# A change to a kernel

A Trainium2 kernel in raw Bass. Each change is traced through the code before it is run; then its result is given, and at the end why.

## The inputs

From the reference program:

~~~python
kernel_name = 'mk_cond_seq_d1_seqx_r2_440f1b'
~~~

The reference program's inputs, by name, type and shape:

~~~text
x: float32 [8, 512, 576]
cond_1152: float32 [8, 576]
L0_cond_qkv_w: float32 [576, 1728]
L0_cond_qkv_b: float32 [1728]
L0_cond_out_w: float32 [576, 576]
L0_cond_out_b: float32 [576]
L0_cond_w1: float32 [576, 2304]
L0_cond_b1: float32 [2304]
L0_cond_w2: float32 [2304, 576]
L0_cond_b2: float32 [576]
L0_cond_ada_w: float32 [576, 3456]
L0_cond_ada_b: float32 [3456]
~~~

## The kernel

This version passes the check below. Parts that the changes do not touch are left out, as marked.

~~~python
import concourse.bass as bass
from concourse import mybir
F32 = mybir.dt.float32
F32R = mybir.dt.float32r
ACT = mybir.ActivationFunctionType
ALU = mybir.AluOpType
AX_X = mybir.AxisListType.X
B, T, D = 8, 512, 576
H, HD = 16, 36
E = 4 * D
P = 128
EPS = 1e-6
NT = T // P
NK = 5
TAIL = D - 4 * P
DP = NK * P
NQ = 4
HQ = H // NQ
NC = 2 * D // P
QW = HQ * HD
UN = 2 * H
VW = 2 * HD + 1
MW = HD + 2
HALF = D // 2
NJ = E // P
YA = 256
YB = D - YA
T_BANK = (1, 0, 1, 0, 0)
SCALE = float(HD) ** -0.5
RAW = E
# ... lines 31 to 40 left out
def slot_writes(b, c):
    return b * 16 * (5 - c % 2) + 16 * (c // 2) + 16
class Layout:
    def __init__(self, nc, base):
        self.nc, self.at = nc, base
    def tile(self, name, shape, dtype=F32):
        n = 4
        for s in shape[1:]:
            n *= s
        t = self.nc.alloc_sbuf_tensor_at(name, shape, dtype, offset=self.at)
        self.at += (n + 31) // 32 * 32
        return t
def f32(ap):
    return ap.bitcast(F32)
# ... lines 55 to 58 left out
        for k, unit in enumerate((8, 8, 9, 10, 11)):
# ... lines 60 to 63 left out
        for c, unit in enumerate((13, 15, 18, 21, 24, 27, 30)):
            jobs[unit].append(("P", c))
        for t, unit in enumerate((19, 22, 25, 28)):
# ... lines 67 to 73 left out
PROLOGUE = ([("T", k) for k in range(NK)] + [("P", c) for c in range(NC - 1)]
            + [("V", 0, t) for t in range(NT)] + [("V", 1, 0), ("V", 1, 1), ("M", 0)])
JOBS = {True: unit_jobs(True), False: unit_jobs(False)}
N_BODY = len(in_order(JOBS[True]))
# ... lines 78 to 83 stand in the diff
    def full(self, job):
        return self.first + self.jobs.index(job) + 1
    def before(self, job):
        earlier = [j for j in self.jobs[:self.jobs.index(job)] if self.bank(j) == self.bank(job)]
        return earlier[-1] if earlier else None
    def bank(self, job):
# ... lines 90 to 92 left out
def conditioned_block(nc, x, cond_t, wqk, bqk, wv, bv, wo, bo, w1, b1, w2, b2, ada_w, ada_b, out):
    base = (nc.sbuf_base + 63) // 64 * 64
    lay = Layout(nc, base)
    sem = nc.alloc_semaphore
    mods = nc.dram_tensor("mods", [6, B, D], F32, kind="Internal").ap()
    qk_scr = nc.dram_tensor("qk_scr", [B, 2, 2 * D, T], F32, kind="Internal").ap()
    x1 = nc.dram_tensor("x1", [B, T, D], F32, kind="Internal").ap()
    bias_o = nc.dram_tensor("bias_o", [D], F32, kind="Internal").ap()
    ident = lay.tile("ident", [P, P])
    stats = lay.tile("stats", [P, NT, 2, 6])
    moments = lay.tile("moments", [P, NT, 2])
# ... lines 104 to 110 stand in the diff
    bqk_sb = lay.tile("bqk_sb", [P, NC])
# ... lines 112 to 143 stand in the diff
    a_end = lay.at
    lay.at = e_at
    e_f = lay.tile("e_f", [P, 2, 2 * T])
# ... lines 147 to 183 stand in the diff
    scs = nc.alloc_psum_tensor("scs", [P, 2, 512], F32)
    y_pair = pv
    y_own = [sct[:, 0, :], sct[:, 1, :], scs[:, 0, :], scs[:, 1, :]]
    def at_psum(t, part):
        return scs[:, t % 2, :] if part == 0 else pv[t % 2][:, 0:P]
# ... lines 189 to 195 stand in the diff
    s_mod_row = sem("s_mod_row")
    s_mod_out = [sem(f"s_mod_out{i}") for i in range(2)]
# ... lines 198 to 202 left out
    mm_full = sem("mm_full")
    xn_in = sem("xn_in")
    xr_in = sem("xr_in")
    modt_in = sem("modt_in")
    m2_in = sem("m2_in")
    c2_done = sem("c2_done")
    chain = sem("chain")
    scaled = sem("scaled")
    var_done = sem("var_done")
    rstd_done = sem("rstd_done")
    xhat_done = sem("xhat_done")
# ... lines 214 to 218 left out
    dense_out = [sem(f"dense_out{i}") for i in range(2)]
# ... lines 220 to 227 left out
    sct_full = sem("sct_full")
# ... lines 229 to 240 left out
    yb_done = sem("yb_done")
    r_add = sem("r_add")
    x1_out = sem("x1_out")
# ... lines 244 to 250 stand in the diff
        src = mods[section:section + 2, b, :]
        for n in range(2):
            eng.dma_start(modt[:, n, 0:4], src[n, 0:4 * P].rearrange("(k p) -> p k", p=P)).then_inc(done, 16)
        tail = src[:, 4 * P:D].rearrange("s (p o) -> p s o", o=1)
        eng.dma_start(modt[0:TAIL, :, 4:5], tail).then_inc(done, 16)
        eng.dma_start(modt[TAIL:P, :, 4:5], tail).then_inc(done, 16)
    def load_rows(eng, dst, src, done):
        eng.dma_start(dst[:, 0:4, :], src[0:4 * P, :].rearrange("(k p) n -> p k n", p=P)).then_inc(done, 16)
# ... lines 259 to 265 left out
    def _(sp):
# ... lines 267 to 270 left out
        def load_stack(b, q, half, units=None):
# ... lines 272 to 279 left out
            for dst, first, parts in ((qs[par], 0, (0, 1, 0)), (ks[par], QW, (0, 0, 1))):
                at = 2 * QW * q + first + 2 * half * HD
# ... lines 282 to 285 left out
        def load_neg(count, q):
            sp.wait_ge(neg_done, count)
            for n in range(2):
                sp.dma_start(f32(qs[q % 2][3 * HD + n:3 * HD + n + 1, :, :]), f32(negmax[:, n, :])
                             ).then_inc(rows_in[q % 2], 16)
# ... lines 291 to 296 stand in the diff
        load_rows(sp, cond_sb, cond_t, s_small)
# ... lines 298 to 303 stand in the diff
        load_rows(sp, raw[0], ada_w[:, 0:D], s_ada[0])
        load_rows(sp, raw[1], ada_w[:, D:2 * D], s_ada[1])
        load_x(0, xn_in)
# ... lines 307 to 340 left out
        def body(b, has_next):
            if has_next:
                sp.wait_ge(x1_out, b * 64 + 16)
                load_x(b + 1, xn_in)
# ... lines 345 to 350 stand in the diff
            if has_next:
                sp.wait_ge(mm_full, body_uses(b, has_next).full(("T", NK - 1)))
            sp.wait_ge(x1_out, b * 64 + 16)
# ... lines 354 to 359 stand in the diff
            load_neg(b * NQ + 3, 2)
            if has_next:
                write_chunk(b + 1, 1)
            load_stack(b, 3, 1, b * UN + 8)
            if has_next:
# ... lines 365 to 370 stand in the diff
                write_chunk(b + 1, 4)
                write_chunk(b + 1, 5)
                load_stack(b + 1, 1, 0, b * UN + 24)
                load_neg(b * NQ + 5, 0)
# ... lines 375 to 380 stand in the diff
        with sp.Fori(0, B - 1) as b:
            body(b, True)
        body(B - 1, False)
# ... lines 384 to 426 stand in the diff
    @block.gpsimd
    def _(pool):
        def inverse_deviation(count, var_sem, done):
            pool.wait_ge(var_sem, NT * count)
            pool.tensor_tensor(rstd[:, :], moments[:, :, 1], eps_half[:, 0, :], ALU.add).then_inc(done, 1)
            pool.wait_ge(done, 2 * count - 1)
            pool.tensor_tensor(rstd[:, :], rstd[:, :], eps_half[:, 1, :], ALU.pow).then_inc(done, 1)
# ... lines 434 to 459 left out
        pool.memset(f32(v_sb[:, :, :, VW - 1:VW]), 1.0).then_inc(s_const, 1)
        pool.sem_inc(r_add, 1)
        def body(b, has_next):
            for h in range(H):
                pool.wait_ge(pvhi_done, b * H + h + 1)
                pool.tensor_tensor(pv_lo[:, h % 2, :], pv_f[:, h % 2, :], f32(pv_hi[:, h % 2, :]), ALU.subtract
# ... lines 466 to 471 stand in the diff
                    pool.wait_ge(c2_done, b * (NT + 1) + 1)
                    pool.wait_ge(xr_in, b * 64 + 64)
                if H // 2 + 2 <= h < H // 2 + 2 + NT:
                    t = h - H // 2 - 2
                    pool.tensor_tensor(xt[:, t, 0:D], xt[:, t, 0:D], c2_sb[:, :], ALU.add).then_inc(c2_done, 1)
            for t in range(NT):
                if t == 0:
                    pool.wait_ge(c2_done, b * (NT + 1) + NT + 1)
                pool.wait_ge(yb_done, b * 2 * NT + 2 * t + 3)
                pool.tensor_tensor(xt[:, t, 0:D], xt[:, t, 0:D], resid_tmp[:, :], ALU.add).then_inc(r_add, 1)
        with pool.Fori(0, B - 1) as b:
            body(b, True)
        body(B - 1, False)
# ... lines 485 to 501 stand in the diff
    def _(act):
        def chunk_hi(b, c, uses):
            act.wait_ge(mm_full, uses.full(("P", c)))
            act.wait_ge(dense_out[c % 2], slot_writes(b, c))
            act.activation(dense[:, c % 2, 0, :], mm[uses.bank(("P", c))][:, :], ACT.Identity,
                           bias=bqk_sb[:, c:c + 1]).then_inc(p_hi, 1)
# ... lines 508 to 513 left out
        def modulate(b, k, uses):
            act.wait_ge(mm_full, uses.full(("T", k)))
            if k == 0:
                act.wait_ge(modt_in, b * 64 + 64)
            if k >= 2:
                act.wait_ge(y_done, b * NK + k - 1)
            act.activation(y_tmp[:, k % 2, :], mm[uses.bank(("T", k))][:, :], ACT.Identity,
# ... lines 521 to 527 stand in the diff
            act.activation(dst[:, :, col:col + D], raw[2 + n % 2][:, :, :], ACT.Copy).then_inc(s_w_hi, 1)
        act.wait_ge(s_const, 9)
        act.activation(merge[:, :], merge_f[:, :], ACT.Copy).then_inc(s_const, 1)
# ... lines 531 to 537 left out
        act.wait_ge(mm_full, pro.full(("M", 0)))
        act.activation(negmax[:, 0, :], mm[pro.bank(("M", 0))][0:HQ, :], ACT.Copy).then_inc(neg_hi, 1)
        act.sem_inc(sct_free, 1)
        def head_out(b, h):
            act.wait_ge(pv_done, b * UN + 2 * h + 4)
            if h >= 2:
# ... lines 544 to 549 stand in the diff
                n = b * UN + unit
                act.wait_ge(sct_full, n + 2)
                act.wait_ge(pv_done, n + 1)
                act.activation(e_f[:, unit % 2, :].rearrange("p (k t) -> p k t", k=2), sct[:, :, :],
                               ACT.Exp, scale=SCALE).then_inc(sct_free, 1)
# ... lines 555 to 562 left out
                act.activation(e_hi[:, unit % 2, :], e_f[:, unit % 2, :], ACT.Copy).then_inc(ehi_done, 1)
                for job in JOBS[has_next][unit]:
                    if job[0] == "P":
                        chunk_hi(p_batch(uses, job[1]), job[1], uses)
                    elif job[0] == "V":
                        v_high(job[1], job[2], uses)
                    elif job[0] == "T":
# ... lines 570 to 579 stand in the diff
                for n, (lo, hi) in enumerate(((0, 4), (4, 5))):
                    act.wait_ge(x_full, b * 2 * NT + 2 * t + n + 1)
                    if t >= 2 and n == 0:
                        act.wait_ge(mm_full, uses.full(("Y", t - 2, 1)))
                    act.activation(at_hi[:, t % 2, lo:hi, :], at_psum(t, n).rearrange("p (k t) -> p k t", t=P),
                                   ACT.Copy).then_inc(at_hi_done, 1)
        with act.Fori(0, B - 1) as b:
            body(b, True)
        body(B - 1, False)
# ... lines 589 to 615 stand in the diff
                if j >= 2:
                    act.wait_ge(s["m2_done"], b * NJ + j - 1)
                act.activation(g_f[:, j % 2, :], mm[(j + 1) % 2][:, :], ACT.Gelu_apprx_tanh,
# ... lines 619 to 632 stand in the diff
    def _(dve):
        def moments_of(b, tile_in, in_sem, ch, done, t):
            if t == 0:
                dve.wait_ge(in_sem, b * 64 + 64)
            dve.bn_stats(stats[:, t, 0, :], tile_in[:, t, 0:HALF]).then_inc(ch, 1)
            dve.bn_stats(stats[:, t, 1, :], tile_in[:, t, HALF:D]).then_inc(ch, 1)
            dve.wait_ge(ch, b * 3 * NT + 3 * t + 2)
            dve.sem_inc(ch, 1)
            dve.bn_aggr(moments[:, t, :], stats[:, t, :, :]).then_inc(done, 1)
        def normalise(b, tile, rs, sc, done, t):
            if t == 0:
                dve.wait_ge(rs, b * 2 + 2)
            dve.tensor_scalar(tile[:, t, 0:D], tile[:, t, 0:D], moments[:, t, 0:1], rstd[:, t:t + 1],
                              ALU.subtract, ALU.mult).then_inc(sc, 1)
            dve.wait_ge(sc, b * NT + t + 1)
            dve.tensor_copy(tile[:, t, D:DP], tile[:, t, 4 * P:D]).then_inc(done, 1)
# ... lines 649 to 652 left out
        def chunk_low(b, c, uses):
            dve.wait_ge(p_hi, b * NC + c + 1)
            bank = uses.bank(("P", c))
            dve.scalar_tensor_tensor(dense[:, c % 2, 1, :], mm[bank][:, :], bqk_sb[:, c:c + 1],
                                     f32(dense[:, c % 2, 0, :]), ALU.add, ALU.subtract).then_inc(p_done, 1)
        def v_low(half, t, uses):
            dve.wait_ge(vhi_done, v_count(uses, half, t) + 1)
            heads = slice(half * H // 2, (half + 1) * H // 2)
            dve.tensor_tensor(v_sb[:, t, heads, HD:2 * HD],
                              mm[uses.bank(("V", half, t))][:, 0:HALF].rearrange("p (h d) -> p h d", d=HD),
                              f32(v_sb[:, t, heads, 0:HD]), ALU.subtract).then_inc(v_done, 1)
# ... lines 664 to 729 left out
        def norm(b, h):
            dve.wait_ge(o_full, b * H + h + 1)
            src = pv[h % 2][:, 0:NT * 64].rearrange("p (t c) -> p t c", c=64)
            dve.reciprocal(rden[:, h % 4, :, :], src[:, :, HD:HD + 1]).then_inc(rden_done, 1)
# ... lines 734 to 739 stand in the diff
                q, u = divmod(unit, 8)
                n = b * UN + unit
                tiles = SCORE_TILES.get(u, ()) if q < 3 or has_next else ()
# ... lines 743 to 763 left out
                if has_next:
                    for t in {2: (0,), 3: (1,), 4: (2,), 5: (3,)}.get(unit, ()):
# ... lines 766 to 779 stand in the diff
                    dve.tensor_tensor(at_lo[:, t % 2, lo:hi, :], at_psum(t, n).rearrange("p (k t) -> p k t", t=P),
                                      f32(at_hi[:, t % 2, lo:hi, :]), ALU.subtract).then_inc(at_done, 1)
            def times_m2(t):
                for half in range(2):
                    bank = uses.bank(("Y", t, half))
                    cols = slice(half * HALF, (half + 1) * HALF)
                    dve.wait_ge(mm_full, uses.full(("Y", t, half)))
# ... lines 787 to 802 left out
        body(B - 1, False)
        dve.wait_ge(yb_done, 2 * NT * B + 1)
        dve.sem_inc(a_over, 1)
# ... lines 806 to 841 stand in the diff
                dve.wait_ge(s["c5_done"], b * (NT + 1) + NT + 1)
            dve.wait_ge(s["o_add"], b * NT + t + 1)
            pair = y_pair[t // 2][:, YA * (t % 2):YA * (t % 2) + YA]
            dve.tensor_tensor(y_out[:, 0:YA], pair, m5_sb[:, 0:YA], ALU.mult).then_inc(s["yo_done"], 1)
            dve.tensor_tensor(y_out[:, YA:D], y_own[t][:, 0:YB], m5_sb[:, YA:D], ALU.mult
                              ).then_inc(s["yo_done"], 1)
            dve.wait_ge(s["yo_done"], b * 2 * NT + 2 * t + 3)
            dve.tensor_tensor(xr[:, t, :], xr[:, t, :], y_out[:, :], ALU.add).then_inc(s["o_add"], 1)
# ... lines 850 to 859 stand in the diff
            add_sums(b, 0)
            add_sums(b, 1)
            if has_next:
# ... lines 863 to 871 stand in the diff
    def _(pe):
        def bank_free(uses, job):
            b, last = uses.b, uses.before(job)
            if last is None:
                if uses.jobs is not PROLOGUE:
                    pe.wait_ge(yb_done, b * 2 * NT + 1)
# ... lines 878 to 890 left out
        def split_product(acc, w_hi, w_lo, y_h, y_l, chunks=range(NK), before=None):
            for k in chunks:
# ... lines 893 to 895 left out
                for n, (w, y) in enumerate(terms):
                    last = pe.matmul(acc, w(k), y(k), start=(k == 0 and n == 0), stop=(k == NK - 1 and n == 1))
            return last
        def project(b, c, uses, part=None):
            job = ("P", c)
            if part != 1:
                bank_free(uses, job)
                if c == 0:
                    pe.wait_ge(y_done, b * NK + NK)
            cols = slice(c * P, (c + 1) * P)
            last = split_product(mm[uses.bank(job)][:, :], lambda k: wqk_hi[:, k, cols],
                                 lambda k: wqk_lo[:, k, cols], lambda k: y_hi[:, k, :],
                                 lambda k: y_lo[:, k, :], (range(NK), range(2), range(2, NK))[
                                     0 if part is None else part + 1])
            if part != 0:
                last.then_inc(mm_full, 1)
        def project_v(half, t, uses):
            job = ("V", half, t)
            bank = uses.bank(job)
            bank_free(uses, job)
            cols = slice(half * HALF, (half + 1) * HALF)
            toks = slice(t * P, (t + 1) * P)
            acc = mm[bank][:, 0:HALF]
            n = 0
            for k in range(NK - 1):
                for lhs, rhs in ((y_hi, wv_hi), (y_hi, wv_lo), (y_lo, wv_hi)):
                    pe.matmul(acc, lhs[:, k, toks], rhs[:, k, cols], start=(n == 0), stop=False)
                    n += 1
            pe.matmul(acc, y_hi[:, 4, toks], wv_hi[:, 4, cols], start=False, stop=False)
            pe.matmul(acc, y_lo[:, 4, toks], wv_hi[:, 4, cols], start=False, stop=True).then_inc(mm_full, 1)
# ... lines 926 to 993 left out
        def product(b, unit):
            h, pair = divmod(unit, 2)
# ... lines 996 to 998 left out
            for kk in range(2):
                for part, e in enumerate((e_hi, e_lo)):
                    last = pe.matmul(pv[h % 2][0:VW, :], v_sb[:, 2 * pair + kk, h, :],
# ... lines 1002 to 1004 left out
            last.then_inc(pv_done, 1)
        def merge_head(b, h):
            pe.wait_ge(pvlo_done, b * H + h + 1)
            for t in range(NT):
                for n, part in enumerate((pv_hi, pv_lo)):
# ... lines 1010 to 1015 stand in the diff
                q, u = divmod(unit, 8)
# ... lines 1017 to 1027 left out
                for kk in range(2):
                    kt = 2 * (unit % 2) + kk
                    last = pe.matmul(sct[:, kk, :], ks[par][:, h % HQ, kt * P:(kt + 1) * P],
# ... lines 1031 to 1054 left out
                for job in JOBS[has_next].get(unit + 1, ()):
                    if job[0] == "P":
                        project(p_batch(uses, job[1]), job[1], uses, 0)
                for tile in tiles[1:2]:
                    scores(sn + tile, nq, tile)
                if unit >= 1:
# ... lines 1061 to 1073 stand in the diff
                        pe.wait_ge(at_done, b * 2 * NT + 2 * (t - 2) + n + 1)
                    for m, k in enumerate(chunks):
                        last = pe.transpose(at_psum(t, n)[:, m * P:(m + 1) * P], attn[:, t, k * P:(k + 1) * P],
                                            ident[:, :])
                    last.then_inc(x_full, 1)
            def output(t):
                pe.wait_ge(at_done, b * 2 * NT + 2 * t + 2)
                for half in range(2):
                    job = ("Y", t, half)
                    bank = uses.bank(job)
# ... lines 1084 to 1092 left out
                    pe.matmul(acc, at_lo[:, t % 2, 4, :], wo_hi[:, 4, cols], start=False, stop=True
                              ).then_inc(mm_full, 1)
            pe.wait_ge(o_done, b * (H + 1) + H + 1)
            transpose_attn(0)
# ... lines 1097 to 1102 stand in the diff
                    transpose_attn(t + 2)
        with pe.Fori(0, B - 1) as b:
            body(b, True)
        body(B - 1, False)
# ... lines 1107 to 1124 stand in the diff
                pe.wait_ge(s["ztmp_done"], b * NK + (3, 5)[j])
            else:
                pe.wait_ge(s["g_done"], b * NJ + j)
            cols = slice(j * P, (j + 1) * P)
            split_product(mm[bank][:, :], lambda k: w1_hi[:, k, cols], lambda k: w1_lo[:, k, cols],
                          lambda k: z_hi[:, k, :], lambda k: z_lo[:, k, :],
                          before=(lambda k: pe.wait_ge(s["z_done"], b * NK + k + 1)) if j == 0 else None
# ... lines 1132 to 1147 stand in the diff
            up(b, 0)
            for j in range(1, NJ):
                up(b, j)
                if j < NJ - 1:
                    down(b, j - 1)
            if has_next:
                transpose_b(b + 1, 0)
                transpose_b(b + 1, 1)
            down(b, NJ - 2)
            if has_next:
                transpose_b(b + 1, 2)
                transpose_b(b + 1, 3)
# ... lines 1160 to 1168 stand in the diff
    slow.__exit__(None, None, None)
def kernel(**inputs):
# ... lines 1171 to 1186 left out
    for name, v in laid.items():
        v = _np.ascontiguousarray(v)
        arrays[f"in_{name}"] = v
        args.append(nc.dram_tensor(f"in_{name}", v.shape, _mybir.dt.from_np(v.dtype), kind="ExternalInput").ap())
    args.append(nc.dram_tensor("out_x", (B, T, D), F32, kind="ExternalOutput").ap())
# ... lines 1192 to 1194 left out
~~~

## The check

Each version is built for the chip and then run in the instruction-level simulator with its race detector on. The run must end, and the outputs must be finite and agree with the reference within bounds. A version can fail by a data race, a semaphore race, a deadlock, NaN or inf, wrong values, a read of memory that it has not written, or a refusal by the build. The simulator fills memory that was never written with NaN and refuses most reads of bytes that still belong to an earlier tile.

## Change 1, to the kernel above

~~~diff
--- before.py
+++ after.py
@@ -78,6 +78,8 @@
 assert N_BODY % 2 == 0
 SCORE_TILES = {0: (0, 1), 1: (2, 3, 4), 2: (5, 6, 7), 3: (8, 9, 10), 4: (11, 12, 13), 5: (14, 15)}
 N_SCORE = HQ * NT
+PIECE_UNITS = (7, 15, 22, 25, 28)
+PIECE_CHUNKS = (1, 5, 9, 13)
 class Uses:
     def __init__(self, first, jobs, b=0):
         self.first, self.jobs, self.b = first, jobs, b
@@ -104,7 +106,8 @@
     rstd = lay.tile("rstd", [P, NT])
     eps_half = lay.tile("eps_half", [P, 2, NT])
     modt = lay.tile("modt", [P, 2, NK])
-    phase_base = lay.at
+    b1_sb = lay.tile("b1_sb", [P, NJ])
+    small_at = lay.at
     nident = lay.tile("nident", [P, P])
     merge_f = lay.tile("merge_f", [VW, MW])
     merge = lay.tile("merge", [VW, MW], F32R)
@@ -112,32 +115,35 @@
     rowmax = lay.tile("rowmax", [P, NT, H])
     rden = lay.tile("rden", [P, 4, NT, 1])
     negmax = lay.tile("negmax", [HQ, 2, T], F32R)
+    small_end = weights_at = lay.at
     wqk_hi = lay.tile("wqk_hi", [P, NK, 2 * D], F32R)
     wqk_lo = lay.tile("wqk_lo", [P, NK - 1, 2 * D], F32R)
     wv_hi = lay.tile("wv_hi", [P, NK, D], F32R)
     wv_lo = lay.tile("wv_lo", [P, NK - 1, D], F32R)
-    wo_hi = lay.tile("wo_hi", [P, NK, D], F32R)
-    wo_lo = lay.tile("wo_lo", [P, NK - 1, D], F32R)
     y_hi = lay.tile("y_hi", [P, NK, T], F32R)
     y_lo = lay.tile("y_lo", [P, NK, T], F32R)
     y_tmp = lay.tile("y_tmp", [P, 2, T])
     dense = lay.tile("dense", [P, 2, 2, T], F32R)
+    v_at = lay.at
+    v_sb = lay.tile("v_sb", [P, NT, H, VW], F32R)
+    v_end = lay.at
+    wo_hi = lay.tile("wo_hi", [P, NK, D], F32R)
+    wo_lo = lay.tile("wo_lo", [P, NK - 1, D], F32R)
+    attn = lay.tile("attn", [P, NT, DP])
     xt = lay.tile("xt", [P, NT, DP])
-    attn = lay.tile("attn", [P, NT, DP])
     resid_tmp = lay.tile("resid_tmp", [P, D])
     c2_sb = lay.tile("c2_sb", [P, D])
     m2_sb = lay.tile("m2_sb", [P, D])
     pv_hi = lay.tile("pv_hi", [VW, 2, T], F32R)
     pv_at = lay.at
     pv_lo = lay.tile("pv_lo", [VW, 2, T], F32R)
-    pv_end = lay.at
+    stacks_at = lay.at
     lay.at = pv_at
     pv_f = lay.tile("pv_f", [VW, 2, T])
-    assert lay.at == pv_end
-    shared = lay.at
-    qs = [lay.tile(f"qs{i}", [3 * HD + 2, HQ, T], F32R) for i in range(2)]
-    ks = [lay.tile(f"ks{i}", [3 * HD + 2, HQ, T], F32R) for i in range(2)]
-    v_sb = lay.tile("v_sb", [P, NT, H, VW], F32R)
+    qs, ks = [], []
+    for i in range(2):
+        qs.append(lay.tile(f"qs{i}", [3 * HD + 2, HQ, T], F32R))
+        ks.append(lay.tile(f"ks{i}", [3 * HD + 2, HQ, T], F32R))
     e_at = lay.at
     e_lo = lay.tile("e_lo", [P, 2, 2 * T], F32R)
     e_hi = lay.tile("e_hi", [P, 2, 2 * T], F32R)
@@ -147,37 +153,52 @@
     lay.at = e_at
     at_hi = lay.tile("at_hi", [P, 2, NK, P], F32R)
     at_lo = lay.tile("at_lo", [P, 2, NK, P], F32R)
-    lay.at = shared
+    at_end = lay.at
+    lay.at = stacks_at
     raw = [lay.tile(f"raw{i}", [P, NK, D]) for i in range(4)]
     cond_sb = lay.tile("cond_sb", [P, NK, B])
     cond_e = lay.tile("cond_e", [P, NK, B])
     cond_s = lay.tile("cond_s", [P, NK, B])
-    mod_row = lay.tile("mod_row", [B, 2, D])
-    adab_sb = lay.tile("adab_sb", [B, 6, D])
     bv_sb = lay.tile("bv_sb", [P, NK])
     bo_row = lay.tile("bo_row", [1, D])
     assert lay.at <= a_end <= nc.sbuf_usable_end, (lay.at, a_end)
-    lay.at = phase_base
+    lay.at = v_at
+    mod_row = lay.tile("mod_row", [B, 2, D])
+    adab_sb = lay.tile("adab_sb", [B, 6, D])
+    assert lay.at <= v_end
+    lay.at = weights_at
     w1_hi = lay.tile("w1_hi", [P, NK, E], F32R)
     w1_lo = lay.tile("w1_lo", [P, NK - 1, E], F32R)
-    w2_hi = lay.tile("w2_hi", [P, NJ, D], F32R)
-    w2_lo = lay.tile("w2_lo", [P, NJ, D], F32R)
-    b1_sb = lay.tile("b1_sb", [P, NJ])
-    m5_sb = lay.tile("m5_sb", [P, D])
+    raw_at = lay.at
+    raw_b = lay.tile("raw_b", [P, RAW])
     c5_sb = lay.tile("c5_sb", [P, D])
-    raw_at = lay.at
+    assert lay.at <= v_at
+    lay.at = raw_at
+    xr = lay.tile("xr", [P, NT, D])
+    lay.at = v_at
+    w2_pieces = [lay.tile(f"w2_piece{m}", [P, 4, 2, D], F32R) for m in range(NJ // 4)]
+    assert w2_pieces and lay.at <= stacks_at
+    lay.at = stacks_at
+    xn = lay.tile("xn", [P, NT, DP])
+    assert lay.at <= stacks_at + (e_at - stacks_at) // 2
     z_hi = lay.tile("z_hi", [P, NK, T], F32R)
     z_lo = lay.tile("z_lo", [P, NK, T], F32R)
-    g_f = lay.tile("g_f", [P, 2, T])
+    assert lay.at <= e_at
     h_hi = lay.tile("h_hi", [P, 2, T], F32R)
     h_lo = lay.tile("h_lo", [P, 2, T], F32R)
-    xn = lay.tile("xn", [P, NT, DP])
-    xr = lay.tile("xr", [P, NT, D])
-    y_out = lay.tile("y_out", [P, D])
-    b_end = lay.at
-    lay.at = raw_at
-    raw2 = [lay.tile(f"raw2_{i}", [P, RAW]) for i in range(3)]
-    assert lay.at <= b_end <= nc.sbuf_usable_end, b_end
+    w2_last = [lay.tile(f"w2_last{i}", [P, D], F32R) for i in range(2)]
+    assert lay.at >= at_end
+    g_f = lay.tile("g_f", [P, 2, T])
+    w2_last.append(lay.tile("w2_last2", [P, D], F32R))
+    assert lay.at <= nc.sbuf_usable_end
+    lay.at = small_at
+    m5_sb = lay.tile("m5_sb", [P, D])
+    w2_last.append(lay.tile("w2_last3", [P, D], F32R))
+    assert lay.at <= small_end
+    y_out = c5_sb
+    def w2_part(j, part):
+        m, i = divmod(j, 4)
+        return w2_pieces[m][:, i, part, :] if m < len(w2_pieces) else w2_last[2 * i + part][:, :]
     mm = [nc.alloc_psum_tensor(f"mm{i}", [P, 512], F32) for i in range(2)]
     pv = [nc.alloc_psum_tensor(f"pv{i}", [P, 512], F32) for i in range(2)]
     sct = nc.alloc_psum_tensor("sct", [P, 2, 512], F32)
@@ -189,7 +210,6 @@
     s_const = sem("s_const")
     s_small = sem("s_small")
     s_ada = [sem(f"s_ada{i}") for i in range(2)]
-    s_raw = sem("s_raw")
     s_rawk = [sem(f"s_rawk{i}") for i in range(4)]
     s_cond = sem("s_cond")
     s_mod_full = sem("s_mod_full")
@@ -244,7 +264,7 @@
     sp_steps = sem("sp_steps")
     a_over = sem("a_over")
     sems_b = {n: sem("b_" + n) for n in (
-        "small w_hi w_lo mm_full xn_in xr_in modt_in m5_in chain var_done rstd_done c5_done"
+        "raw w_hi w_lo mm_full xn_in xr_in modt_in m5_in chain var_done rstd_done c5_done"
         " scaled xhat_done ztmp_done zhi_done z_done g_done hhi_done h_done m2_done yo_done"
         " o_add out").split()}
     def gather_mod(eng, section, b, done):
@@ -291,6 +311,25 @@
         def load_x(b, done):
             for t in range(NT):
                 sp.dma_start(xt[:, t, 0:D], x[b, t * P:(t + 1) * P, :]).then_inc(done, 16)
+        def load_piece(n):
+            if n > 0:
+                sp.wait_ge(sems_b["w_hi"], n)
+                sp.wait_ge(sems_b["w_lo"], n)
+            raw_in = sems_b["raw"]
+            if n < 4:
+                sp.dma_start(raw_b[:, :], w1[n * P:(n + 1) * P, :]).then_inc(raw_in, 16)
+            elif n == 4:
+                sp.dma_start(raw_b[0:TAIL, :], w1[4 * P:D, :]).then_inc(raw_in, 16)
+                sp.dma_start(raw_b[TAIL:P, :], w1[4 * P:D, :]).then_inc(raw_in, 16)
+            else:
+                j = 4 * (n - 5)
+                m = min(4, NJ - j)
+                sp.dma_start(raw_b[:, 0:m * D].rearrange("p (j n) -> p j n", n=D),
+                             w2[j * P:(j + m) * P, :].rearrange("(j p) n -> p j n", p=P)).then_inc(raw_in, 16)
+        def load_x1(b):
+            for t in range(NT):
+                sp.dma_start(xn[:, t, 0:D], x1[b, t * P:(t + 1) * P, :]).then_inc(sems_b["xn_in"], 16)
+            gather_mod(sp, 3, b, sems_b["modt_in"])
         for s in dense_out:
             sp.sem_inc(s, 16)
         sp.sem_inc(x1_out, 16)
@@ -298,6 +337,7 @@
         for s in range(6):
             sp.dma_start(adab_sb[:, s, :], ada_b[s * D:(s + 1) * D].partition_broadcast(B)).then_inc(s_small, 16)
         sp.dma_start(bqk_sb[:, :], bqk).then_inc(s_small, 16)
+        sp.dma_start(b1_sb[:, :], b1).then_inc(s_small, 16)
         sp.dma_start(bv_sb[:, 0:4], bv[0:4 * P].rearrange("(k p) -> p k", p=P)).then_inc(s_small, 16)
         sp.dma_start(bv_sb[0:TAIL, 4:5], bv[4 * P:D].rearrange("(p o) -> p o", o=1)).then_inc(s_small, 16)
         sp.dma_start(bo_row[:, :], bo.rearrange("(o n) -> o n", o=1)).then_inc(s_small, 16)
@@ -345,6 +385,10 @@
                 sp.wait_ge(y_done, b * NK + NK)
                 gather_mod(sp, 0, b + 1, modt_in)
             write_chunk(b, NC - 1)
+            if not has_next:
+                for i in range(2):
+                    sp.wait_ge(dense_out[i], slot_writes(b, NC - 1 - i) + 16)
+                load_piece(0)
             load_stack(b, 2, 0, b * UN)
             load_neg(b * NQ + 2, 1)
             load_stack(b, 2, 1, b * UN)
@@ -354,6 +398,8 @@
             load_x(b, xr_in)
             sp.dma_start(m2_sb[:, :], mods[2, b].partition_broadcast(P)).then_inc(m2_in, 16)
             sp.dma_start(c2_sb[:, :], bias_o.partition_broadcast(P)).then_inc(m2_in, 16)
+            if not has_next:
+                load_piece(1)
             load_stack(b, 3, 0, b * UN + 8)
             if has_next:
                 write_chunk(b + 1, 0)
@@ -365,6 +411,8 @@
                 write_chunk(b + 1, 2)
                 load_stack(b + 1, 0, 0, b * UN + 16)
                 write_chunk(b + 1, 3)
+            else:
+                load_piece(2)
             load_neg(b * NQ + 4, 3)
             if has_next:
                 load_stack(b + 1, 0, 1, b * UN + 16)
@@ -375,6 +423,12 @@
                 write_chunk(b + 1, 6)
                 load_stack(b + 1, 1, 1, b * UN + 24)
                 write_chunk(b + 1, 7)
+            else:
+                load_piece(3)
+                sp.wait_ge(sct_full, b * UN + 24 + 1)
+                load_x1(0)
+                for n in range(4, 7):
+                    load_piece(n)
             for t in range(NT):
                 sp.wait_ge(r_add, b * NT + t + 2)
                 sp.dma_start(x1[b, t * P:(t + 1) * P, :], xt[:, t, 0:D]).then_inc(x1_out, 16)
@@ -384,43 +438,27 @@
         sp.wait_ge(x1_out, 64 * B + 16)
         s = sems_b
         sp.wait_ge(a_over, 4)
-        sp.dma_start(b1_sb[:, :], b1).then_inc(s["small"], 16)
-        for n in range(10):
-            if n >= 3:
-                sp.wait_ge(s["w_hi"], n - 2)
-                sp.wait_ge(s["w_lo"], n - 2)
-            slot, done = raw2[n % 3], s_rawk[n % 3]
-            if n < 4:
-                sp.dma_start(slot[:, :], w1[n * P:(n + 1) * P, :]).then_inc(done, 16)
-            elif n == 4:
-                sp.dma_start(slot[0:TAIL, :], w1[4 * P:D, :]).then_inc(done, 16)
-                sp.dma_start(slot[TAIL:P, :], w1[4 * P:D, :]).then_inc(done, 16)
-            else:
-                j = 4 * (n - 5)
-                m = min(4, NJ - j)
-                sp.dma_start(slot[:, 0:m * D].rearrange("p (j n) -> p j n", n=D),
-                             w2[j * P:(j + m) * P, :].rearrange("(j p) n -> p j n", p=P)).then_inc(done, 16)
+        sp.wait_ge(s["z_done"], NK)
+        load_x1(1)
+        for n in range(7, 10):
+            load_piece(n)
         sp.wait_ge(s["w_hi"], 10)
         sp.wait_ge(s["w_lo"], 10)
-        def load_x1(b):
-            for t in range(NT):
-                sp.dma_start(xn[:, t, 0:D], x1[b, t * P:(t + 1) * P, :]).then_inc(s["xn_in"], 16)
-            gather_mod(sp, 3, b, s["modt_in"])
-        load_x1(0)
         def body_b(b, has_next):
             sp.wait_ge(s["out"], b * 64 + 16)
             sp.dma_start(m5_sb[:, :], mods[5, b].partition_broadcast(P)).then_inc(s["m5_in"], 16)
             sp.dma_start(c5_sb[:, :], b2.partition_broadcast(P)).then_inc(s["m5_in"], 16)
             for t in range(NT):
                 sp.dma_start(xr[:, t, :], x1[b, t * P:(t + 1) * P, :]).then_inc(s["xr_in"], 16)
-            if has_next:
+            if has_next and not (isinstance(b, int) and b == 0):
                 sp.wait_ge(s["z_done"], b * NK + NK)
                 load_x1(b + 1)
             for t in range(NT):
                 sp.wait_ge(s["o_add"], b * NT + t + 2)
                 sp.dma_start(out[b, t * P:(t + 1) * P, :], xr[:, t, :]).then_inc(s["out"], 16)
         sp.sem_inc(s["out"], 16)
-        with sp.Fori(0, B - 1) as b:
+        body_b(0, True)
+        with sp.Fori(1, B - 1) as b:
             body_b(b, True)
         body_b(B - 1, False)
         sp.wait_ge(s["out"], 64 * B + 16)
@@ -466,6 +504,8 @@
                                    ).then_inc(pvlo_done, 1)
                 if h == 1 and has_next:
                     inverse_deviation(b + 2, var_done, rstd_done)
+                if h == 13 and not has_next:
+                    inverse_deviation(1, sems_b["var_done"], sems_b["rstd_done"])
                 if h == H // 2 + 2:
                     pool.wait_ge(m2_in, b * 32 + 32)
                     pool.tensor_tensor(c2_sb[:, :], c2_sb[:, :], m2_sb[:, :], ALU.mult).then_inc(c2_done, 1)
@@ -485,17 +525,17 @@
         pool.wait_ge(r_add, NT * B + 1)
         pool.sem_inc(a_over, 1)
         s = sems_b
-        inverse_deviation(1, s["var_done"], s["rstd_done"])
         def body_b(b, has_next):
+            if has_next:
+                inverse_deviation(b + 2, s["var_done"], s["rstd_done"])
             pool.wait_ge(s["m5_in"], b * 32 + 32)
             pool.tensor_tensor(c5_sb[:, :], c5_sb[:, :], m5_sb[:, :], ALU.mult).then_inc(s["c5_done"], 1)
             pool.wait_ge(s["c5_done"], b * (NT + 1) + 1)
             pool.wait_ge(s["xr_in"], b * 64 + 64)
             for t in range(NT):
                 pool.tensor_tensor(xr[:, t, :], xr[:, t, :], c5_sb[:, :], ALU.add).then_inc(s["c5_done"], 1)
-            if has_next:
-                inverse_deviation(b + 2, s["var_done"], s["rstd_done"])
-        with pool.Fori(0, B - 1) as b:
+        body_b(0, True)
+        with pool.Fori(1, B - 1) as b:
             body_b(b, True)
         body_b(B - 1, False)
     @block.scalar
@@ -521,7 +561,7 @@
                            bias=modt[:, 0, k:k + 1], scale=modt[:, 1, k:k + 1]).then_inc(ytmp_done, 1)
             act.wait_ge(ytmp_done, b * NK + k + 1)
             act.activation(y_hi[:, k, :], y_tmp[:, k % 2, :], ACT.Copy).then_inc(yhi_done, 1)
-        act.wait_ge(s_small, 48 + 96 + 64)
+        act.wait_ge(s_small, 48 + 96 + 80)
         act.activation(cond_e[:, :, :], cond_sb[:, :, :], ACT.Exp, scale=-1.0).then_inc(s_cond, 1)
         for n, (dst, col) in enumerate(((wqk_hi, 0), (wqk_hi, D), (wv_hi, 0), (wo_hi, 0))):
             act.wait_ge(s_rawk[n], 48)
@@ -544,6 +584,28 @@
                 act.wait_ge(o_full, b * H + h - 1)
             act.activation(pv_f[:, h % 2, :], pv[h % 2][0:VW, :], ACT.Copy)
             act.activation(pv_hi[:, h % 2, :], pv[h % 2][0:VW, :], ACT.Copy).then_inc(pvhi_done, 1)
+        def modulate_b(b, k, full):
+            act.wait_ge(sems_b["mm_full"], full)
+            if k == 0:
+                act.wait_ge(sems_b["modt_in"], b * 64 + 64)
+            if k >= 2:
+                act.wait_ge(sems_b["z_done"], b * NK + k - 1)
+            elif not (isinstance(b, int) and b == 0):
+                act.wait_ge(sems_b["h_done"], b * NJ + k - 1)
+            act.activation(g_f[:, k % 2, :], mm[T_BANK[k]][:, :], ACT.Identity, bias=modt[:, 0, k:k + 1],
+                           scale=modt[:, 1, k:k + 1]).then_inc(sems_b["ztmp_done"], 1)
+            act.wait_ge(sems_b["ztmp_done"], b * NK + k + 1)
+            act.activation(z_hi[:, k, :], g_f[:, k % 2, :], ACT.Copy).then_inc(sems_b["zhi_done"], 1)
+        def piece_high(n):
+            act.wait_ge(sems_b["raw"], 16 * (n + 1 + (n >= 4)))
+            if n < 5:
+                act.activation(w1_hi[:, n, :], raw_b[:, :], ACT.Copy).then_inc(sems_b["w_hi"], 1)
+            elif n < 9:
+                act.activation(w2_pieces[n - 5][:, :, 0, :], raw_b[:, :].rearrange("p (j n) -> p j n", n=D),
+                               ACT.Copy).then_inc(sems_b["w_hi"], 1)
+            else:
+                act.activation(w2_part(NJ - 2, 0), raw_b[:, 0:D], ACT.Copy)
+                act.activation(w2_part(NJ - 1, 0), raw_b[:, D:2 * D], ACT.Copy).then_inc(sems_b["w_hi"], 1)
         def body(b, has_next):
             uses = body_uses(b, has_next)
             for unit in range(UN):
@@ -570,10 +632,17 @@
                         modulate(b + 1, job[1], uses)
                 if unit % 2 == 0 and unit >= 2:
                     head_out(b, unit // 2 - 1)
+                if not has_next and unit in PIECE_UNITS:
+                    piece_high(PIECE_UNITS.index(unit))
+            if has_next:
+                chunk_hi(b + 1, 7, uses)
             head_out(b, H - 1)
             if has_next:
-                chunk_hi(b + 1, 7, uses)
                 v_high(1, 0, uses)
+            else:
+                for k in range(NK):
+                    modulate_b(0, k, k + 1)
+                piece_high(5)
             for t in range(NT):
                 if t == 2 and has_next:
                     v_high(1, 1, uses)
@@ -589,27 +658,6 @@
         act.wait_ge(at_hi_done, 2 * NT * B)
         act.sem_inc(a_over, 1)
         s = sems_b
-        for n in range(10):
-            act.wait_ge(s_rawk[n % 3], 48 + 16 * (n // 3 + 1) + (16 if n % 3 == 1 and n >= 4 else 0))
-            if n < 5:
-                dst, src = w1_hi[:, n, :], raw2[n % 3][:, :]
-            else:
-                j = 4 * (n - 5)
-                m = min(4, NJ - j)
-                dst, src = w2_hi[:, j:j + m, :], raw2[n % 3][:, 0:m * D].rearrange("p (j n) -> p j n", n=D)
-            act.activation(dst, src, ACT.Copy).then_inc(s["w_hi"], 1)
-        def modulate_b(b, k, full):
-            act.wait_ge(s["mm_full"], full)
-            if k == 0:
-                act.wait_ge(s["modt_in"], b * 64 + 64)
-            if k >= 2:
-                act.wait_ge(s["z_done"], b * NK + k - 1)
-            elif not (isinstance(b, int) and b == 0):
-                act.wait_ge(s["h_done"], b * NJ + k - 1)
-            act.activation(g_f[:, k % 2, :], mm[T_BANK[k]][:, :], ACT.Identity, bias=modt[:, 0, k:k + 1],
-                           scale=modt[:, 1, k:k + 1]).then_inc(s["ztmp_done"], 1)
-            act.wait_ge(s["ztmp_done"], b * NK + k + 1)
-            act.activation(z_hi[:, k, :], g_f[:, k % 2, :], ACT.Copy).then_inc(s["zhi_done"], 1)
         def body_b(b, has_next):
             for j in range(NJ):
                 act.wait_ge(s["mm_full"], b * (NK + NJ) + NK + j + 1)
@@ -619,14 +667,16 @@
                                bias=b1_sb[:, j:j + 1]).then_inc(s["g_done"], 1)
                 act.wait_ge(s["g_done"], b * NJ + j + 2)
                 act.activation(h_hi[:, j % 2, :], g_f[:, j % 2, :], ACT.Copy).then_inc(s["hhi_done"], 1)
+                if isinstance(b, int) and b == 0 and j in PIECE_CHUNKS:
+                    piece_high(6 + PIECE_CHUNKS.index(j))
             if has_next:
                 for k in range(NK):
                     modulate_b(b + 1, k, (b + 1) * (NK + NJ) + k + 1)
         act.sem_inc(s["g_done"], 1)
-        act.wait_ge(s["small"], 16)
-        for k in range(NK):
-            modulate_b(0, k, k + 1)
-        with act.Fori(0, B - 1) as b:
+        act.wait_ge(a_over, 4)
+        act.wait_ge(x1_out, 64 * B + 16)
+        body_b(0, True)
+        with act.Fori(1, B - 1) as b:
             body_b(b, True)
         body_b(B - 1, False)
     @block.vector
@@ -734,6 +784,31 @@
             dve.wait_ge(rden_done, b * H + h + 1)
             dve.tensor_tensor(attn[:, :, h * HD:(h + 1) * HD], src[:, :, 0:HD],
                               rden[:, h % 4, :, :].to_broadcast([P, NT, HD]), ALU.mult).then_inc(o_done, 1)
+        def piece_low(n):
+            dve.wait_ge(sems_b["w_hi"], n + 1)
+            if n < 4:
+                dve.tensor_tensor(w1_lo[:, n, :], raw_b[:, :], f32(w1_hi[:, n, :]), ALU.subtract
+                                  ).then_inc(sems_b["w_lo"], 1)
+            elif n == 4:
+                dve.tensor_tensor(w1_hi[TAIL:P, 4, :], raw_b[TAIL:P, :], f32(w1_hi[TAIL:P, 4, :]),
+                                  ALU.subtract).then_inc(sems_b["w_lo"], 1)
+            elif n < 9:
+                w = w2_pieces[n - 5]
+                dve.tensor_tensor(w[:, :, 1, :], raw_b[:, :].rearrange("p (j n) -> p j n", n=D),
+                                  f32(w[:, :, 0, :]), ALU.subtract).then_inc(sems_b["w_lo"], 1)
+            else:
+                for i in range(2):
+                    last = dve.tensor_tensor(w2_part(NJ - 2 + i, 1), raw_b[:, i * D:(i + 1) * D],
+                                             f32(w2_part(NJ - 2 + i, 0)), ALU.subtract)
+                last.then_inc(sems_b["w_lo"], 1)
+        def moments_b(b, t):
+            moments_of(b, xn, sems_b["xn_in"], sems_b["chain"], sems_b["var_done"], t)
+        def normalise_b(b, t):
+            normalise(b, xn, sems_b["rstd_done"], sems_b["scaled"], sems_b["xhat_done"], t)
+        def z_low(b, k):
+            dve.wait_ge(sems_b["zhi_done"], b * NK + k + 1)
+            dve.tensor_tensor(z_lo[:, k, :], g_f[:, k % 2, :], f32(z_hi[:, k, :]), ALU.subtract
+                              ).then_inc(sems_b["z_done"], 1)
         def body(b, has_next):
             uses = body_uses(b, has_next)
             for unit in range(UN):
@@ -766,14 +841,26 @@
                         moments_of(b + 1, xt, xn_in, chain, var_done, t)
                     for t in {6: (0, 1), 7: (2, 3)}.get(unit, ()):
                         normalise(b + 1, xt, rstd_done, scaled, xhat_done, t)
+                else:
+                    if unit in PIECE_UNITS:
+                        piece_low(PIECE_UNITS.index(unit))
+                    for t in {26: (0, 1), 27: (2, 3)}.get(unit, ()):
+                        moments_b(0, t)
+                    for t in {29: (0, 1), 30: (2, 3)}.get(unit, ()):
+                        normalise_b(0, t)
+            if has_next:
+                chunk_low(b + 1, 7, uses)
             norm(b, H - 2)
             if has_next:
-                chunk_low(b + 1, 7, uses)
+                v_low(1, 0, uses)
+            else:
+                for k in range(NK):
+                    z_low(0, k)
             norm(b, H - 1)
             dve.wait_ge(o_done, b * (H + 1) + H)
             dve.tensor_copy(attn[:, :, D:DP], attn[:, :, 4 * P:D]).then_inc(o_done, 1)
-            if has_next:
-                v_low(1, 0, uses)
+            if not has_next:
+                piece_low(5)
             def transposed_low(t):
                 for n, (lo, hi) in enumerate(((0, 4), (4, 5))):
                     dve.wait_ge(at_hi_done, b * 2 * NT + 2 * t + n + 1)
@@ -806,36 +893,10 @@
         s = sems_b
         dve.sem_inc(s["yo_done"], 1)
         dve.sem_inc(s["o_add"], 1)
-        for n in range(10):
-            dve.wait_ge(s["w_hi"], n + 1)
-            r = raw2[n % 3]
-            if n < 4:
-                dve.tensor_tensor(w1_lo[:, n, :], r[:, :], f32(w1_hi[:, n, :]), ALU.subtract).then_inc(s["w_lo"], 1)
-            elif n == 4:
-                dve.tensor_tensor(w1_hi[TAIL:P, 4, :], r[TAIL:P, :], f32(w1_hi[TAIL:P, 4, :]),
-                                  ALU.subtract).then_inc(s["w_lo"], 1)
-            else:
-                j = 4 * (n - 5)
-                m = min(4, NJ - j)
-                dve.tensor_tensor(w2_lo[:, j:j + m, :], r[:, 0:m * D].rearrange("p (j n) -> p j n", n=D),
-                                  f32(w2_hi[:, j:j + m, :]), ALU.subtract).then_inc(s["w_lo"], 1)
-        def norm_b(b, first):
-            if first:
-                for t in range(NT):
-                    moments_of(b, xn, s["xn_in"], s["chain"], s["var_done"], t)
-            else:
-                for t in range(NT):
-                    normalise(b, xn, s["rstd_done"], s["scaled"], s["xhat_done"], t)
-        norm_b(0, True)
-        norm_b(0, False)
         def hidden_low(b, j):
             dve.wait_ge(s["hhi_done"], b * NJ + j + 1)
             dve.tensor_tensor(h_lo[:, j % 2, :], g_f[:, j % 2, :], f32(h_hi[:, j % 2, :]), ALU.subtract
                               ).then_inc(s["h_done"], 1)
-        def z_low(b, k):
-            dve.wait_ge(s["zhi_done"], b * NK + k + 1)
-            dve.tensor_tensor(z_lo[:, k, :], g_f[:, k % 2, :], f32(z_hi[:, k, :]), ALU.subtract
-                              ).then_inc(s["z_done"], 1)
         def add_sums(b, t):
             if t == 0:
                 dve.wait_ge(s["m2_done"], b * NJ + NJ)
@@ -850,10 +911,14 @@
         def body_b(b, has_next):
             for j in range(NJ):
                 hidden_low(b, j)
-                if has_next and j == 6:
-                    norm_b(b + 1, True)
-                if has_next and j == 8:
-                    norm_b(b + 1, False)
+                if isinstance(b, int) and b == 0 and j in PIECE_CHUNKS:
+                    piece_low(6 + PIECE_CHUNKS.index(j))
+                if has_next and j in (6, 7):
+                    for t in (2 * j - 12, 2 * j - 11):
+                        moments_b(b + 1, t)
+                if has_next and j in (10, 11):
+                    for t in (2 * j - 20, 2 * j - 19):
+                        normalise_b(b + 1, t)
             if has_next:
                 for k in range(4):
                     z_low(b + 1, k)
@@ -863,9 +928,8 @@
                 z_low(b + 1, 4)
             add_sums(b, 2)
             add_sums(b, 3)
-        for k in range(NK):
-            z_low(0, k)
-        with dve.Fori(0, B - 1) as b:
+        body_b(0, True)
+        with dve.Fori(1, B - 1) as b:
             body_b(b, True)
         body_b(B - 1, False)
     @block.tensor
@@ -1010,6 +1074,17 @@
                     last = pe.matmul(pv[h % 2][:, 64 * t:64 * t + MW], part[:, h % 2, t * P:(t + 1) * P],
                                      merge[:, :], start=(n == 0), stop=(n == 1))
             last.then_inc(o_full, 1)
+        def transpose_b(b, k):
+            bank = T_BANK[k]
+            if k == 0:
+                pe.wait_ge(sems_b["xhat_done"], b * NT + NT)
+            if k >= 2:
+                pe.wait_ge(sems_b["ztmp_done"], b * NK + (1, 2, 4)[k - 2])
+            elif not (isinstance(b, int) and b == 0):
+                pe.wait_ge(sems_b["g_done"], b * NJ + k)
+            for t in range(NT):
+                last = pe.transpose(mm[bank][:, t * P:(t + 1) * P], xn[:, t, k * P:(k + 1) * P], ident[:, :])
+            last.then_inc(sems_b["mm_full"], 1)
         def body(b, has_next):
             uses = body_uses(b, has_next)
             for unit in range(UN):
@@ -1061,13 +1136,16 @@
                     product(b, unit - 1)
                 for tile in tiles[2:]:
                     scores(sn + tile, nq, tile)
+            if has_next:
+                project(b + 1, 7, uses)
             product(b, UN - 1)
             merge_head(b, H - 2)
             if has_next:
-                project(b + 1, 7, uses)
+                project_v(1, 0, uses)
+            else:
+                for k in range(NK):
+                    transpose_b(0, k)
             merge_head(b, H - 1)
-            if has_next:
-                project_v(1, 0, uses)
             def transpose_attn(t):
                 for n, chunks in enumerate((range(4), (4,))):
                     if t >= 2:
@@ -1097,6 +1175,8 @@
             transpose_attn(1)
             if has_next:
                 project_v(1, 1, uses)
+            if not has_next:
+                pe.wait_ge(sems_b["ztmp_done"], NK)
             for t in range(NT):
                 output(t)
                 if t + 2 < NT:
@@ -1107,18 +1187,6 @@
         pe.wait_ge(mm_full, len(PROLOGUE) + N_BODY * (B - 1) + len(in_order(JOBS[False])))
         pe.sem_inc(a_over, 1)
         s = sems_b
-        pe.wait_ge(s["w_lo"], 10)
-        def transpose_b(b, k):
-            bank = T_BANK[k]
-            if k == 0:
-                pe.wait_ge(s["xhat_done"], b * NT + NT)
-            if k >= 2:
-                pe.wait_ge(s["ztmp_done"], b * NK + (1, 2, 4)[k - 2])
-            elif not (isinstance(b, int) and b == 0):
-                pe.wait_ge(s["g_done"], b * NJ + k)
-            for t in range(NT):
-                last = pe.transpose(mm[bank][:, t * P:(t + 1) * P], xn[:, t, k * P:(k + 1) * P], ident[:, :])
-            last.then_inc(s["mm_full"], 1)
         def up(b, j):
             bank = (j + 1) % 2
             if j < 2:
@@ -1132,16 +1200,18 @@
                           ).then_inc(s["mm_full"], 1)
         def down(b, j):
             pe.wait_ge(s["h_done"], b * NJ + j + 1)
+            if isinstance(b, int) and b == 0 and j % 4 == 0:
+                pe.wait_ge(s["w_lo"], 6 + j // 4)
             if j == 0:
                 pe.wait_ge(s["yo_done"], b * 2 * NT + 1)
             for t in range(NT):
                 toks = slice(t * P, (t + 1) * P)
                 pair = y_pair[t // 2][:, YA * (t % 2):YA * (t % 2) + YA]
-                for n, (lhs, rhs) in enumerate(((h_hi, w2_hi), (h_hi, w2_lo), (h_lo, w2_hi))):
-                    pe.matmul(pair, lhs[:, j % 2, toks], rhs[:, j, 0:YA],
+                for n, (lhs, rhs) in enumerate(((h_hi, 0), (h_hi, 1), (h_lo, 0))):
+                    pe.matmul(pair, lhs[:, j % 2, toks], w2_part(j, rhs)[:, 0:YA],
                               start=(j == 0 and n == 0 and t % 2 == 0), stop=(j == NJ - 1 and n == 2),
                               skip_group_check=True)
-                    last = pe.matmul(y_own[t][:, 0:YB], lhs[:, j % 2, toks], rhs[:, j, YA:D],
+                    last = pe.matmul(y_own[t][:, 0:YB], lhs[:, j % 2, toks], w2_part(j, rhs)[:, YA:D],
                                      start=(j == 0 and n == 0), stop=(j == NJ - 1 and n == 2))
             return last.then_inc(s["m2_done"], 1)
         def body_b(b, has_next):
@@ -1160,9 +1230,10 @@
             down(b, NJ - 1)
             if has_next:
                 transpose_b(b + 1, 4)
-        for k in range(NK):
-            transpose_b(0, k)
-        with pe.Fori(0, B - 1) as b:
+        pe.wait_ge(yb_done, 2 * NT * B + 1)
+        pe.wait_ge(s["w_lo"], 5)
+        body_b(0, True)
+        with pe.Fori(1, B - 1) as b:
             body_b(b, True)
         body_b(B - 1, False)
     block.__exit__(None, None, None)
~~~

### Trace

**Step 1. The diff in order.**
- Constants `PIECE_UNITS`, `PIECE_CHUNKS`.
- Layout: `b1_sb` becomes permanent. `v_sb`, `wo_*`, `attn`, `xt` move, and so do `mod_row` and `adab_sb`. Phase-B tiles overlay phase-A tiles, `w2_pieces` and `w2_last` replace `w2_hi`/`w2_lo`, and `y_out = c5_sb`.
- Semaphores: `s_raw` and `b_small` go, `b_raw` comes.
- SP: `load_piece` and `load_x1` enter `body(7, False)`; `s_small` gains 16; pieces 7 to 9 load later; iteration 0 is peeled.
- Pool: first `inverse_deviation` at h == 13, later ones at the head of `body_b`.
- ACT and DVE: pieces and batch 0 modulation enter the last A body; chunk 7 moves earlier on both, V(1,0) only on DVE.
- PE: `transpose_b(0,k)` before `merge_head(15)`; new waits on `ztmp_done`, `yb_done`, `w_lo`.

**Step 2. Space, in bytes per partition.** Before `small_at`: 512+192+32+16+32+64+96 = 944. The small block is 512+160+160+64+256+64+4096 = 5312; `m5_sb` plus `w2_last3` is 4608, which fits. Relative to `weights_at`: y_hi starts at 62208, y_lo 72448, y_tmp 82688, dense 86784, `v_at` 94976, wo_hi 113664, wo_lo 125184, attn 134400, xt 144640, resid 154880, pv_hi 161792, pv_lo 165888, `stacks_at` 169984, `e_at` 202752, `a_end` 219136.
Phase B: w1 ends at 82944, raw_b at 92160, c5_sb at 94464 (≤ 94976). Four pieces end at 168704 (≤ 169984). xn ends at 180224 (≤ 186368), z_hi 190464, z_lo 200704 (≤ 202752), h_lo 208896, w2_last1 213504 (≥ `at_end` 212992), g_f 217600, w2_last2 219904.
The new top is 219904+6256 = 226160 over the base. The old phase B top was 848+225120 = 225968, which fitted. Growth is 192 bytes; `sbuf_usable_end` and the base are not printed. Against 224 KiB = 229376, 3216 bytes remain for the base. Initial raws end at 218880 and mod_row+adab take 18432 of 18688, so these asserts hold.

**Step 3. Does raw_b (82944 to 92160) meet a live y_tmp or dense?** `load_piece(0)` waits for dense_out[0] ≥ 560+64+16+16 = 656, which is 16+8·80, and dense_out[1] ≥ 448+48+16+16 = 528, which is 16+8·64. Both are full totals, so all dense stores have landed. y_tmp was consumed before y_done, which chunk 0 waited for.

**Step 4. Do the w1 pieces overwrite live weights?** w1_hi[0] (0 to 9216) lies in wqk_hi; chunk 8 of batch 7 is stored before piece 0 loads. w1_lo[0] (46080 to 55296) lies in wv. Its last readers are V(1,2) and V(1,3); their units are left out, but `("T",0)` at unit 8 overwrites y_hi in the other batches, so they belong before it, and `piece_low(0)` runs at the end of unit 7. w1_lo[1..3] cover wv_lo, y_hi, y_lo and 256 bytes of y_tmp, all dead.

**Step 5. Piece counts and SP blocking.** Raw thresholds are 16, 32, 48, 64, then 96 for n = 4 (two DMAs), then 112; they match. SP waits for w_hi and w_lo at 1 (unit 7) before piece 1, 2 (unit 15) before piece 2, 3 (unit 22), 4 (unit 25), 5 (unit 28), 6 (after the loop). The stack for quad 3 sits behind piece 1 and its negatives behind piece 2, both released before quad 3 starts. No cycle is found. The x1 stores wait behind w_lo 6, which does not need them.

**Step 6. xn over qs0 and ks0.** SP waits `sct_full ≥ 7*32+25`. ACT's `n + 2` for unit n shows an offset of one, so 25 means units 0 to 23 are scored: quad 2 is over. xn ends inside ks0. x1[0] was stored (x1_out ≥ 464 waited), and modt's last reader precedes y_done.

**Step 7. Batch 0 statistics.** Moments at units 26 and 27 wait for xn_in 64. Pool at h == 13 needs `head_out(13)`, ACT unit 28, then var_done 4. DVE unit 29 waits for rstd_done 2. ACT unit 28 needs nothing from DVE unit 29, so there is no cycle.

**Step 8. Batch 0 transposes.** k = 0 waits for xhat_done 4, after DVE's earlier mm reads. k = 2, 3, 4 wait for ztmp 1, 2, 4; banks 1,0,1,0,0 make these the right previous readers. `z_low(0)` follows `norm(14)`, which needs `merge_head(14)`, issued before the transposes. `head_out(15)` waits only for merges up to 13. Y products follow `ztmp_done ≥ 5`, so the mm banks are drained.
g_f (213504 to 217600) overlaps e_hi. Its first write follows `head_out(15)`, whose pv_done 7·32+34 means every product is complete, and it lies above at_lo. Piece 5 over v_sb is protected by the same wait.

**Step 9. Moved V(1,0) and chunk 7 with `has_next`.** PE project 7, product 31, merge 14, V(1,0), merge 15; ACT chunk_hi 7, head_out 15, v_high; DVE chunk_low 7, norm 14, v_low, norm 15. Orders agree, and v_high writes v_sb after the last product's pv_done.

**Step 10. Phase B pieces 6 to 9.** ACT waits for a_over 4 and x1_out 528 first, so wo, attn, xt and pv tiles are free. High and low parts come at j = 1, 5, 9, 13. PE `down(0,j)` waits for w_lo 6, 7, 8, 9, 10 at j = 0, 4, 8, 12, 16: each piece precedes its use. w2_last maps 16 to tiles 0,1 and 17 to tiles 2,3. h_lo ends where w2_last0 starts.

**Step 11. xr on raw_b and y_out on c5_sb.** SP loads xr after w_hi and w_lo reach 10. Rstd for batch 1 no longer waits for xr, because Pool's call now stands first; otherwise DVE j = 10 would never reach j = 13. y_out is written after c5_done NT+1, and c5 is reloaded after all outputs of the batch. `load_x1(1)` waits for z_done 5, which covers xn and modt reads; the peeled body skips its duplicate.

**Step 12. Prologue.** s_small totals 48+96+80 = 224, as ACT now waits. Other waiters on it, if any, are in omitted lines. v_sb now covers mod_row and adab_sb; the old v_sb (32768 to 51456 of the shared area) also covered mod_row, up to 51168, so the ones memset needed that ordering before. Whether v_high for t = 0 follows the last mod_row store is decided in omitted lines.

**Step 13. Weighing.** No printed line gives a fault. The riskiest new access is xn over qs0/ks0, closed by `sp.wait_ge(sct_full, b * UN + 24 + 1)`. What remains is the hidden prologue ordering (a possible race) and the unknown SBUF limit. The forecast is a pass.

Verdict before the run: it passes the check (chance of passing: 77 in 100).

### Result

The version passed the check.

## Why change 1 passed

A near version deadlocked:

~~~text
DeadlockException: Deadlock detected!
simulate(): machine quiescent with 58 timeline(s) still parked — deadlock:
  core 0 I-1184: parked on SemWait { wait: SyncWait { sync_type: semaphore, id: 161, ant_name: Some("yb_done"), wait_mode: sem_ge_imm, wait_value: Some(59), wait_reg: None }, receive_overhead_ns: 35 }
  core 0 I-2142: parked on SemWait { wait: SyncWait { sync_type: semaphore, id: 182, ant_name: Some("b_z_done"), wait_mode: sem_ge_imm, wait_value: Some(1), wait_reg: None }, receive_overhead_ns: 8 }
[cut]
~~~

From that version to this one:

~~~diff
--- before.py
+++ after.py
@@ -439,4 +439,6 @@
         s = sems_b
         sp.wait_ge(a_over, 4)
+        sp.wait_ge(s["z_done"], NK)
+        load_x1(1)
         for n in range(7, 10):
             load_piece(n)
@@ -449,5 +451,5 @@
             for t in range(NT):
                 sp.dma_start(xr[:, t, :], x1[b, t * P:(t + 1) * P, :]).then_inc(s["xr_in"], 16)
-            if has_next:
+            if has_next and not (isinstance(b, int) and b == 0):
                 sp.wait_ge(s["z_done"], b * NK + NK)
                 load_x1(b + 1)
@@ -525,4 +527,6 @@
         s = sems_b
         def body_b(b, has_next):
+            if has_next:
+                inverse_deviation(b + 2, s["var_done"], s["rstd_done"])
             pool.wait_ge(s["m5_in"], b * 32 + 32)
             pool.tensor_tensor(c5_sb[:, :], c5_sb[:, :], m5_sb[:, :], ALU.mult).then_inc(s["c5_done"], 1)
@@ -531,6 +535,4 @@
             for t in range(NT):
                 pool.tensor_tensor(xr[:, t, :], xr[:, t, :], c5_sb[:, :], ALU.add).then_inc(s["c5_done"], 1)
-            if has_next:
-                inverse_deviation(b + 2, s["var_done"], s["rstd_done"])
         body_b(0, True)
         with pool.Fori(1, B - 1) as b:
@@ -852,10 +854,11 @@
             if has_next:
                 v_low(1, 0, uses)
+            else:
+                for k in range(NK):
+                    z_low(0, k)
             norm(b, H - 1)
             dve.wait_ge(o_done, b * (H + 1) + H)
             dve.tensor_copy(attn[:, :, D:DP], attn[:, :, 4 * P:D]).then_inc(o_done, 1)
             if not has_next:
-                for k in range(NK):
-                    z_low(0, k)
                 piece_low(5)
             def transposed_low(t):
~~~

The tightest place is the tail of the last phase A body. PE issues `transpose_b(0, k)` for all k before `merge_head(b, H - 1)`. The transpose of k = 2 waits for `ztmp_done` 1, k = 3 for 2 and k = 4 for 4. ACT reaches `ztmp_done` 3 and 4 only through `modulate_b` at k = 2 and 3, which wait for `z_done` 1 and 2. Only `z_low` on DVE raises `z_done`.

Here `z_low(0, k)` stands before `norm(b, H - 1)`. DVE then needs only `merge_head(b, H - 2)`, already issued ahead of the transposes.

The near version had these calls after `norm(b, H - 1)`. That norm waits for `o_full` 128, from the merge queued behind `transpose_b(0, 4)`. So PE waited on ACT, ACT on DVE and DVE on PE. The parked wait `b_z_done` 1 is exactly the one of `modulate_b(0, 2)`. The parked `yb_done` 59 = 7·8 + 3 is Pool's residual add at t = 0, a downstream victim. The PE and DVE waits are cut from the message, so those two links come from the code. The other moves in that diff, `load_x1(1)` ahead of pieces 7 to 9 and Pool's `inverse_deviation` to the head of `body_b`, clear phase B waits that DVE never reached in this run: its j = 6 and j = 10 would otherwise wait on loads held back until `w_lo` 10, which DVE raises only at j = 13. The deciding rule also comes from the code: each engine's stream meets its waits in order, so a wait must not stand ahead of the increment that releases it round a cycle.

On a chip. No chip run of this version is shown, and a pass in the simulator leaves that open.

The trace in hindsight. The forecast was right. Step 8 decided it: "`z_low(0)` follows `norm(14)`, which needs `merge_head(14)`, issued before the transposes", with `head_out(15)` needing merges only up to 13. Recounted, ztmp waits 1, 2, 4, the offsets relative to `weights_at` and the thresholds 656, 528 and 528 hold. Step 2 has one false count: `rstd` is 16 bytes but `tile` advances by 32, so the block before `small_at` is 960, not 944. The new top is 226176 over the base, the old one was 225984, and 3200 bytes remain for the base; the growth of 192 stands, and so does the forecast. Step 4 (last V readers) and step 12 (order of the ones memset, `v_high` and the `mod_row` stores) rested on left-out lines, and step 2 left the SBUF limit open. The pass settles the build's space question and shows that the checker found no race in the prologue.

To carry over. When one engine's work is moved ahead of a step that a second engine awaits, follow every wait the moved work needs through all engines. Check that its releasing increment does not stand behind that same step in another queue.
